# A change to a kernel

A Trainium2 kernel in Tile for eight cores. Each change is traced through the code before it is run; then its result is given, and at the end why.

## The inputs

From the reference program:

~~~python
kernel_name = 'mk_rec_standalone_d1_rec_r8_aebe8f'
_drawn_inputs = setup_float32
def setup_float32(seed: int=0):
    np.random.seed(seed)
    _w = jnp.asarray
    def _rec_inputs():
        import jax
        import jax.numpy as jnp
        _rk = jax.random.key(0)
        r_w_features = jax.random.uniform(jax.random.fold_in(_rk, 1), (1024, 5120), jnp.float32, 0.0, 1)
        r_b_features = jax.random.uniform(jax.random.fold_in(_rk, 2), (1024, 5120), jnp.float32, 0.0, 1)
        r_white_to_move = jax.random.uniform(jax.random.fold_in(_rk, 3), (1024, 1), jnp.float32, 0.0, 0.999707)
        return (r_w_features, r_b_features, r_white_to_move)
    r_w_features, r_b_features, r_white_to_move = _rec_inputs()
    def _L0_rec_setup():
        import jax, jax.numpy as jnp
        import numpy as np
        INPUT_LAYER_SIZE = 5120
        L1, L2, L3 = (256, 32, 32)
        key = jax.random.key(0)
        ks = jax.random.split(key, 12)
        B = 512
        w_features = jax.random.uniform(ks[0], (B, INPUT_LAYER_SIZE), dtype=jnp.float32)
        b_features = jax.random.uniform(ks[1], (B, INPUT_LAYER_SIZE), dtype=jnp.float32)
        white_to_move = jax.random.uniform(ks[2], (B, 1), dtype=jnp.float32)
        s_in = 1.0 / np.sqrt(INPUT_LAYER_SIZE)
        s1 = 1.0 / np.sqrt(2 * L1)
        s2 = 1.0 / np.sqrt(L2)
        s3 = 1.0 / np.sqrt(L3)
        W_in = jax.random.uniform(ks[3], (L1, INPUT_LAYER_SIZE), jnp.float32, -s_in, s_in)
        b_in = jax.random.uniform(ks[4], (L1,), jnp.float32, -s_in, s_in)
        W1 = jax.random.uniform(ks[5], (L2, 2 * L1), jnp.float32, -s1, s1)
        b1 = jax.random.uniform(ks[6], (L2,), jnp.float32, -s1, s1)
        W2 = jax.random.uniform(ks[7], (L3, L2), jnp.float32, -s2, s2)
        b2 = jax.random.uniform(ks[8], (L3,), jnp.float32, -s2, s2)
        W3 = jax.random.uniform(ks[9], (1, L3), jnp.float32, -s3, s3)
        b3 = jax.random.uniform(ks[10], (1,), jnp.float32, -s3, s3)
        return {'w_features': w_features, 'b_features': b_features, 'white_to_move': white_to_move, 'W_in': W_in, 'b_in': b_in, 'W1': W1, 'b1': b1, 'W2': W2, 'b2': b2, 'W3': W3, 'b3': b3}
    _L0_rec_all = _L0_rec_setup()
    _L0_rec_in = {k: v for k, v in _L0_rec_all.items() if k in ('W_in', 'b_in', 'W1', 'b1', 'W2', 'b2', 'W3', 'b3')}
    del _L0_rec_all
    return {'r_w_features': r_w_features, 'r_b_features': r_b_features, 'r_white_to_move': r_white_to_move, 'L0_rec_W_in': _L0_rec_in['W_in'], 'L0_rec_b_in': _L0_rec_in['b_in'], 'L0_rec_W1': _L0_rec_in['W1'], 'L0_rec_b1': _L0_rec_in['b1'], 'L0_rec_W2': _L0_rec_in['W2'], 'L0_rec_b2': _L0_rec_in['b2'], 'L0_rec_W3': _L0_rec_in['W3'], 'L0_rec_b3': _L0_rec_in['b3']}
def setup_float32(seed=0):
    import zlib
    import numpy as np
    out = dict(_drawn_inputs(seed))
    spreads = {}
    factors = {}
    for name, (base, spread) in spreads.items():
        noise = np.random.default_rng([zlib.crc32(name.encode()), seed]).standard_normal(out[name].shape)
        drawn = base * np.exp(spread * noise) if base else spread * noise
        out[name] = jnp.asarray(drawn.astype(out[name].dtype))
    for name, factor in factors.items():
        out[name] = (out[name] * factor).astype(out[name].dtype)
    return out
def setup_inputs():
    return {k: jnp.asarray(v).astype(jnp.bfloat16) for k, v in setup_float32(0).items()}
~~~

## The kernel

This version passes the check below.

~~~python
import concourse.bass as bass
import concourse.tile as tile
from concourse import mybir
from concourse.libnrt import (
    PhysicalAddress,
    get_dma_mask_from_physical,
    logical_to_physical_core_id,
)
from concourse.masks import make_identity
BF = mybir.dt.bfloat16
F32 = mybir.dt.float32
ALU = mybir.AluOpType
AF = mybir.ActivationFunctionType
POOL = mybir.EngineType.Pool
KG = ("core_b", "hbm")
PE = mybir.EngineType.PE
def input_shard_spec():
    return {
        "r_w_features": ("core_a", KG),
        "r_b_features": ("core_a", KG),
        "L0_rec_W_in": (None, KG),
    }
def _peer(arm, rank):
    first = arm.logical - arm.logical % 8
    return logical_to_physical_core_id(first + rank, arm.node_id_4 & 1, trn_type="TRN2")
def _pick(mask, taken, n):
    got = [e for e in range(16) if (mask >> e) & 1 and not (taken >> e) & 1][:n]
    assert len(got) == n
    return sum(1 << e for e in got)
def kernel(tc, ins, outs):
    nc = tc.nc
    feats = (ins["r_w_features"], ins["r_b_features"])
    W = ins["L0_rec_W_in"]
    t = ins["r_white_to_move"]
    out = outs[0]
    NB = 5
    NC = 8
    GROUPS = ((0, 1, 2), (3, 4), (5,), (6,))
    SEM = (0, 1, 2, 2)
    NG = 3
    QR = 16
    GR = [QR * len(cs) for cs in GROUPS]
    with (
        tc.sbuf_pool(name="sb", bufs=1) as sb,
        tc.psum_pool(name="acc", bufs=3) as acc,
        tc.psum_pool(name="ps", bufs=1) as ps,
        tc.manual_schedule(),
    ):
        def load(dst, src, eng=nc.sync):
            eng.dma_start(out=dst, in_=src.rearrange("r (a k) -> a r k", a=4))
        WN = [sb.tile([128, 1280], BF, name="WN0")] + [sb.tile([128, 640], BF, name=f"WN1{i}") for i in range(2)]
        FN = [[sb.tile([128, 640], BF, name=f"FN{c}_{x}") for x in range(2)] for c in range(NC)]
        WT = [sb.tile([128, NB, 128], F32, name=f"WT{h}") for h in range(2)]
        FT = [sb.tile([128, NB, 128], F32, name=f"FT{c}") for c in range(NC)]
        def load_w(h):
            if h == 0:
                load(WN[0][:], W[0:128])
            else:
                load(WN[1][:], W[128:192])
                load(WN[2][:], W[192:256])
        def load_f(c, eng=nc.sync, colours=(0, 1)):
            for x in colours:
                load(FN[c][x][:], feats[x][64 * c : 64 * c + 64], eng)
        load_w(0)
        load_f(0)
        load_w(1)
        load_f(1)
        load_f(2, colours=(0,))
        load_f(3, colours=(0,))
        for c in (4, 7, 5, 6):
            load_f(c)
        zer = sb.tile([128, 512], BF, name="zer")
        nc.vector.memset(zer[:], 0.0)
        ones = sb.tile([1, 256], BF, name="ones")
        nc.vector.memset(ones[:], 1.0)
        dump = sb.tile([1, 256], BF, name="dump")
        nc.scalar.activation(out=dump[:], in_=ones[:], func=AF.Copy)
        def warm(n, cols=256):
            wps = acc.tile([128, 256], F32, name="pa")
            for i in range(n):
                nc.tensor.matmul(wps[:, 0:cols], zer[:, 0:128], zer[:, 0:cols], start=True, stop=True)
        warm(13)
        rvL = [sb.tile([128, 4, 32], BF, name=f"rvL{i}") for i in range(2)]
        fin = sb.tile([1, 2, 512], BF, name="fin")
        hid = sb.tile([128, 4, 80], BF, name="hid")
        h2 = [hid[:, i] for i in range(2)]
        h3 = [hid[:, 2 + i] for i in range(2)]
        W1N = sb.tile([128, 512], BF, name="W1N")
        W1T = sb.tile([128, 4, 128], BF, name="W1T")
        W23 = sb.tile([128, 2, 128], BF, name="W23")
        W2T, W3T = W23[:, 0], W23[:, 1]
        nc.scalar.activation(out=W1T[:].rearrange("p m o -> p (m o)"), in_=zer[:], func=AF.Copy)
        nc.scalar.activation(out=W1N[:], in_=zer[:], func=AF.Copy)
        nc.scalar.activation(out=W23[:].rearrange("p m o -> p (m o)"), in_=zer[:, 0:256], func=AF.Copy)
        nil = sb.tile([128, 96], BF, name="nil")
        ident = sb.tile([128, 128], BF, name="ident")
        g = nc.gpsimd
        bin_ = sb.tile([128, 2], BF, name="bin")
        binr = sb.tile([1, 256], BF, name="binr")
        b1c = sb.tile([128, 1], BF, name="b1c")
        tcol = sb.tile([128, 1], BF, name="tcol")
        g.dma_start(out=binr[:], in_=ins["L0_rec_b_in"][:].unsqueeze(0))
        g.memset(b1c[:], 0.0)
        g.memset(tcol[:], 0.0)
        make_identity(nc, ident[:])
        g.memset(fin[:], 0.0)
        g.memset(hid[:], 0.0)
        g.memset(hid[32:33], 1.0)
        g.memset(nil[:], 0.0)
        nident = sb.tile([128, 128], BF, name="nident")
        nc.scalar.activation(out=nident[:], in_=ident[:], func=AF.Copy, scale=-1.0)
        hident = sb.tile([128, 128], BF, name="hident")
        nc.scalar.activation(out=hident[:], in_=ident[:], func=AF.Copy, scale=0.5)
        b4 = sb.tile([128, 2], F32, name="b4")
        tN = sb.tile([128, 2], BF, name="tN")
        tNf = sb.tile([128, 2], F32, name="tNf")
        tO = sb.tile([128, 80], F32, name="tO")
        tO2 = sb.tile([128, 32], F32, name="tO2")
        late = sb.tile([1, 2], BF, name="late")
        W2N = sb.tile([128, 128], BF, name="W2N")
        rv = [sb.tile([128, 4, 4 * n], BF, name=f"rv{i}") for i, n in enumerate(GR[:2])]
        rvG = sb.tile([128, 2, 4, 4 * QR], BF, name="rvG")
        rv += [rvG[:, n] for n in range(2)]
        load_f(2, g, (1,))
        load_f(3, g, (1,))
        pid = g.partition_id()
        half = (pid // 4) * 512
        tN_row = half + 448
        tq = t[bass.ds(half + (pid % 4) * 16, 7 * 64), :].rearrange("(c r) o -> c r o", r=64)
        with nc.allow_non_contiguous_dma(reason="112 rows"):
            g.dma_start(out=tcol[0:112, :], in_=tq[:, 0:16, :])
        with nc.allow_non_contiguous_dma(reason="32 biases"):
            g.dma_start(out=b1c[0:32, :], in_=ins["L0_rec_b1"][:].unsqueeze(1))
        with nc.allow_non_contiguous_dma(reason="64 rows"):
            g.dma_start(
                out=tN[:],
                in_=t[bass.ds(tN_row, 64), :].rearrange("(i u) o -> o i u", u=2).to_broadcast([4, 32, 2]),
            )
        g.memset(W2N[:], 0.0)
        def small_loads():
            nc.sync.dma_start(out=W1N[0:32], in_=ins["L0_rec_W1"][:, :])
            nc.sync.dma_start(out=W2N[0:32, 0:32], in_=ins["L0_rec_W2"][:, :])
            nc.sync.dma_start(out=W2T[32:33, 0:32], in_=ins["L0_rec_b2"][:].unsqueeze(0))
            with nc.allow_non_contiguous_dma(reason="32 weights"):
                nc.sync.dma_start(out=W3T[0:32, 0:1], in_=ins["L0_rec_W3"][:, :].rearrange("o k -> k o"))
            nc.sync.dma_start(out=W3T[32:33, 0:1], in_=ins["L0_rec_b3"][:].unsqueeze(0))
        small_loads()
        def tr_rows(dst, src, n=2):
            nc.vector.transpose(
                out=dst.rearrange("p b (i u) -> p u b i", u=n),
                in_=src.bitcast(F32).rearrange("p (u b j) -> p u b j", u=n, b=NB),
            )
        def tr_w(h):
            if h == 0:
                tr_rows(WT[0][:], WN[0][:], 4)
            else:
                for i in range(2):
                    tr_rows(WT[1][:, :, 64 * i : 64 * i + 64], WN[1 + i][:])
        def tr_f(c, colours=(0, 1)):
            for x in colours:
                tr_rows(FT[c][:, :, 64 * x : 64 * x + 64], FN[c][x][:])
        def bf_view(tile_):
            v = tile_[:].rearrange("p b r -> p (b r)").bitcast(BF)
            return v.rearrange("p (b r e) -> p b e r", b=NB, e=2)
        with tc.collective(
            replica_groups=[list(range(8))],
            shared_outs=[v[:] for v in rv[:2]] + [rvG[:]] + [v[:] for v in rvL] + [fin[:], nil[:]],
            sems=NG + 3,
        ) as cc:
            pa = {}
            fins = (fin[:, :, 0:320], fin[:, :, 320:512])
            def mm(c, h, colours=None):
                if (c, h) not in pa:
                    pa[c, h] = acc.tile([128, 256], F32, name="pa")
                wv, fv = bf_view(WT[h]), bf_view(FT[c])
                for cols in (slice(0, 128),) if colours is None else [slice(64 * x, 64 * x + 64) for x in colours]:
                    for k in range(2 * NB):
                        b, e = divmod(k, 2)
                        nc.tensor.matmul(pa[c, h][:, cols], wv[:, b, e], fv[:, b, e, cols], start=(k == 0), stop=(k == 2 * NB - 1))
            def engines(arm, r, dst, n, taken=0):
                return _pick(get_dma_mask_from_physical(_peer(arm, r), _peer(arm, dst)), taken, n)
            def to(arm, dst, mask, src, ap, sem):
                ph = PhysicalAddress.from_phys(_peer(arm, dst))
                return bass.RemoteDMATransfer(
                    dma_engine_mask=mask, srcs=[src], dsts=[bass.Dst(ap, rid=arm.pa.rid, pnc=ph.pnc, write_sem=sem.sem)]
                )
            def each_core(*sends):
                for arm in tc.SwitchCoreId([POOL], n=512):
                    for send in sends:
                        send(arm, arm.logical % 8)
            def send_group(gi):
                def send(arm, r):
                    A, me = divmod(r, 4)
                    taken, tr = 0, []
                    for d in range(4):
                        m = engines(arm, r, 4 * A + d, 4, taken)
                        taken |= m
                        src = E[gi][:, d].rearrange("p h x i -> p (h x i)")
                        tr.append(to(arm, 4 * A + d, m, src, rv[gi][:, me], cc.sems[SEM[gi]]))
                    cc.remote_dma_fused(tr)
                return send
            def got_groups(*gs):
                cc.wait_inc(cc.sems[SEM[gs[0]]], 16 * len(gs), acquire=[rvG[:] if gi > 1 else rv[gi][:] for gi in gs[:1]])
            def self_signals(*parts):
                def send(arm, r):
                    if r == 0:
                        return
                    me = PhysicalAddress.from_phys(_peer(arm, r)).pnc
                    m = engines(arm, r, r, 16)
                    for k in parts:
                        dst = bass.Dst(
                            nil[:, 16 * k + 16 : 16 * k + 32], rid=arm.pa.rid, pnc=me, write_sem=cc.sems[NG + 2].sem
                        )
                        cc.remote_dma_fused([bass.RemoteDMATransfer(dma_engine_mask=m, srcs=[nil[:, 0:16]], dsts=[dst])])
                return send
            def send_last(i):
                def send(arm, r):
                    A, me = divmod(r, 4)
                    taken, tr = 0, []
                    for d in range(4):
                        m = engines(arm, r, 4 * A + d, 4, taken)
                        taken |= m
                        tr.append(to(arm, 4 * A + d, m, EL[i][:, d], rvL[i][:, me], cc.sems[NG + i]))
                    cc.remote_dma_fused(tr)
                return send
            def got_last(i):
                cc.wait_inc(cc.sems[NG + i], 16, acquire=[rvL[i][:]])
            def send_y(i, y, chunks):
                def send(arm, r):
                    A, me = divmod(r, 4)
                    taken, tr = 0, []
                    for j, c in enumerate(chunks):
                        m = engines(arm, r, 0, 1, taken)
                        taken |= m
                        at = 64 * j + QR * me
                        tr.append(to(arm, 0, m, y[:, QR * j : QR * j + QR], fins[i][:, A, at : at + QR], cc.sems[NG + 2]))
                    cc.remote_dma_fused(tr)
                return send
            def got_y():
                cc.wait_inc(cc.sems[NG + 2], 8 * 8, acquire=[fin[:]])
            E = [sb.tile([128, 4, 2, 2, n], BF, name=f"E{i}") for i, n in enumerate(GR)]
            EL = [sb.tile([128, 4, 32], BF, name=f"EL{i}") for i in range(2)]
            def evac(c, h):
                if c == 7:
                    nc.scalar.activation(
                        out=EL[h][:].rearrange("p q (x i) -> p q x i", x=2),
                        in_=pa[c, h][:, 0:128].rearrange("p (x q i) -> p q x i", x=2, q=4),
                        func=AF.Copy,
                    )
                    return
                gi = [i for i, cs in enumerate(GROUPS) if c in cs][0]
                at = QR * GROUPS[gi].index(c)
                nc.scalar.activation(
                    out=E[gi][:, :, h, :, at : at + QR].rearrange("p q x i -> p x q i"),
                    in_=pa[c, h][:, 0:128].rearrange("p (x q i) -> p x q i", x=2, q=4),
                    func=AF.Identity,
                    bias=b4[:, h : h + 1],
                )
            NM = GR[2] + GR[3]
            NR = [GR[0] + GR[1], NM + QR]
            S0 = sb.tile([128, 4, NR[0]], F32, name="S0")
            S1 = [ps.tile([128, 2, NM], F32, name=f"S1{j}") for j in range(2)]
            S2 = ps.tile([128, 4, QR], F32, name="S2")
            s2 = [sb.tile([128, 2, 4 * GR[i]], F32, name=f"s2{i}") for i in range(2)]
            H1 = {}
            Y = [sb.tile([1, NR[i]], BF, name=f"y{i}") for i in range(2)]
            u0 = sb.tile([128, 2, NR[0]], F32, name="u0")
            d0 = sb.tile([128, 2, NR[0]], F32, name="d0")
            PART = [slice(0, GR[0]), slice(GR[0], NR[0])]
            Sv = S0[:].rearrange("p (h c) r -> p h c r", c=2)
            def add_pairs0(i, eng):
                eng.tensor_tensor(s2[i][:], rv[i][:, 0:2], rv[i][:, 2:4], ALU.add)
            def add0(i, eng):
                s2v = s2[i][:].rearrange("p s (x i) -> p s x i", x=4)
                eng.tensor_tensor(S0[:, :, PART[i]], s2v[:, 0], s2v[:, 1], ALU.add)
            def diff0(i):
                r = PART[i]
                nc.vector.tensor_tensor(d0[:, :, r], Sv[:, :, 0, r], Sv[:, :, 1, r], ALU.subtract)
            def mix0_scale(i):
                r = PART[i]
                wts = tO[:, r].unsqueeze(1).to_broadcast([128, 2, GR[i]])
                nc.vector.tensor_tensor(u0[:, :, r], d0[:, :, r], wts, ALU.mult)
            def mix0_add(i, x):
                r = PART[i]
                op = (ALU.add, ALU.subtract)[x]
                nc.vector.tensor_tensor(AM[0][:, 2 * x : 2 * x + 2, r], Sv[:, :, 1 - x, r], u0[:, :, r], op)
            def reduce1():
                for j, wts in enumerate(((ident, nident), (hident, hident))):
                    o = S1[j][:].rearrange("p h (n i) -> p n h i", n=2)
                    for x in range(2):
                        for s in range(4):
                            v = rvG[:, :, s].rearrange("p n (h x i) -> p n h x i", h=2, x=2)[:, :, :, x]
                            nc.tensor.matmul(o, wts[x][:], v, start=(x == 0 and s == 0), stop=(x == 1 and s == 3))
            def bias2():
                nc.tensor.matmul(
                    S2[:].rearrange("p (x h) i -> p x h i", x=2),
                    ident[:],
                    bin_[:].unsqueeze(1).unsqueeze(3).to_broadcast([128, 2, 2, QR]),
                    start=True,
                    stop=False,
                )
            def reduce2(h):
                o = S2[:].rearrange("p (x h) i -> p h x i", x=2)[:, h]
                for s in range(4):
                    v = rvL[h][:, s].rearrange("p (x i) -> p x i", x=2)
                    nc.tensor.matmul(o, ident[:], v, start=False, stop=(h == 1 and s == 3))
            def clip2():
                nc.vector.tensor_scalar(
                    H1[1][:, :, NM:], S2[:], 0.0, 1.0, ALU.max, ALU.min
                )
            AM = [sb.tile([128, 4, n], BF, name=f"a{i}") for i, n in enumerate((NR[0], NM))]
            for i in range(2):
                H1[i] = sb.tile([128, 4, NR[i]], BF, name=f"h1{i}")
            u1 = sb.tile([128, 2, NM], F32, name="u1")
            def mix1_scale():
                nc.vector.tensor_tensor(u1[:], S1[0][:], tO2[:].unsqueeze(1).to_broadcast([128, 2, NM]), ALU.mult)
            def mix1_add():
                nc.vector.tensor_tensor(AM[1][:, 0:2], S1[1][:], u1[:], ALU.add)
                nc.vector.tensor_tensor(AM[1][:, 2:4], S1[1][:], u1[:], ALU.subtract)
            def clip1(i):
                nc.vector.tensor_scalar(H1[i][:, :, 0 : (NR[0], NM)[i]], AM[i][:], 0.0, 1.0, ALU.max, ALU.min)
            def l1_bias(i):
                nc.tensor.matmul(
                    PL[i][0][:, 0 : NR[i]], ident[:], b1c[:].to_broadcast([128, NR[i]]), start=True, stop=False
                )
            def l1(i):
                for m in range(4):
                    nc.tensor.matmul(PL[i][0][:, 0 : NR[i]], W1T[:, m], H1[i][:, m], start=False, stop=(m == 3))
            def clip(i, layer):
                n = NR[i]
                dst = (h2, h3)[layer - 1][i][0:32, 0:n]
                nc.vector.tensor_scalar(dst, PL[i][layer - 1][0:32, 0:n], 0.0, 1.0, ALU.max, ALU.min)
            def l2(i):
                nc.tensor.matmul(PL[i][1][:, 0 : NR[i]], W2T, h2[i][:, 0 : NR[i]], start=True, stop=True)
            def l3(i):
                nc.tensor.matmul(PL[i][2][:, 0 : NR[i]], W3T, h3[i][:, 0 : NR[i]], start=True, stop=True)
            def ycopy(i):
                src = PL[i][2][0:1, 0 : NR[i]]
                nc.scalar.activation(out=Y[i][:], in_=src, func=AF.Copy)
            def spread_t():
                wp = acc.tile([128, 256], F32, name="pa")[:, 0:112]
                nc.tensor.matmul(wp, tcol[:].to_broadcast([128, 128]), ident[:, 0:112], start=True, stop=True)
                nc.scalar.activation(out=tO[:], in_=wp[:, 0:80], func=AF.Copy)
                nc.scalar.activation(out=tO2[:], in_=wp[:, 80:112], func=AF.Copy, bias=-0.5)
            def small_transposes():
                wp = acc.tile([128, 256], F32, name="pa")
                nc.tensor.matmul(wp[:, 128:160], W2N[:], ident[:, 0:32], start=True, stop=True)
                for m in range(4):
                    nc.tensor.matmul(
                        wp[:, 32 * m : 32 * m + 32], W1N[:, 128 * m : 128 * m + 128], ident[:, 0:32], start=True, stop=True
                    )
                w1 = wp[:, 0:128].rearrange("p (m o) -> p m o", m=4)
                nc.scalar.activation(out=W1T[:, :, 0:32], in_=w1, func=AF.Copy)
                nc.scalar.activation(out=W2T[0:32, 0:32], in_=wp[0:32, 128:160], func=AF.Copy)
            def add7(x):
                nc.vector.tensor_tensor(X7[x][:], FN[7][1 - x][:], p7[:], (ALU.add, ALU.subtract)[x])
            def tr7(x):
                tr_rows(FT[7][:, :, 64 * x : 64 * x + 64], X7[x][:])
            def scale7(u):
                k = slice(320 * u, 320 * u + 320)
                nc.scalar.activation(out=p7[:, k], in_=d7[:, k], func=AF.Copy, scale=tNf[:, u : u + 1])
            def bias_columns():
                wp = acc.tile([128, 256], F32, name="pa")[:, 0:2]
                for h in range(2):
                    nc.tensor.matmul(
                        wp[:, h : h + 1], binr[:, 128 * h : 128 * h + 128], ones[:, 0:1], start=True, stop=True
                    )
                nc.scalar.activation(out=bin_[:], in_=wp, func=AF.Copy)
                nc.scalar.activation(out=b4[:], in_=wp, func=AF.Copy, scale=0.25)
            d7 = sb.tile([128, 640], BF, name="d7")
            p7 = sb.tile([128, 640], BF, name="p7")
            X7 = [sb.tile([128, 640], BF, name=f"X7{x}") for x in range(2)]
            PLL = [ps.tile([128, 512], F32, name=f"PL{i}") for i in range(2)]
            PL = [[p[:, 128 * j : 128 * j + 128] for j in range(3)] for p in PLL]
            def chunk(c):
                for h in range(2):
                    mm(c, h)
                    evac(c, h)
            def by_colour(c):
                for x in range(2):
                    for h in range(2):
                        mm(c, h, (x,))
                for h in range(2):
                    evac(c, h)
            bias_columns()
            warm(4)
            warm(1, 128)
            bias2()
            warm(2)
            tr_w(0)
            tr_f(0)
            tr_w(1)
            mm(0, 0, (0, 1))
            evac(0, 0)
            mm(0, 1)
            evac(0, 1)
            tr_f(1)
            by_colour(1)
            tr_f(2, (1, 0))
            each_core(self_signals(0, 1, 2))
            mm(2, 0, (1, 0))
            evac(2, 0)
            mm(2, 1)
            evac(2, 1)
            tr_f(3)
            mm(3, 0, (0, 1))
            evac(3, 0)
            mm(3, 1)
            evac(3, 1)
            spread_t()
            nc.scalar.activation(out=tNf[:], in_=tN[:], func=AF.Copy)
            tr_f(4)
            nc.vector.tensor_tensor(d7[:], FN[7][0][:], FN[7][1][:], ALU.subtract)
            tr_f(5)
            for h in range(2):
                mm(4, h)
                evac(4, h)
                scale7(h)
            nc.gpsimd.tensor_copy(late[:], FN[5][0][0:1, 0:2])
            each_core(send_group(0), send_group(1))
            got_groups(0)
            add_pairs0(0, nc.gpsimd)
            add0(0, nc.gpsimd)
            by_colour(5)
            tr_f(6)
            add7(0)
            add7(1)
            tr7(0)
            tr7(1)
            by_colour(6)
            by_colour(7)
            each_core(self_signals(3), send_group(2), send_group(3), send_last(0), send_last(1))
            small_transposes()
            got_groups(1)
            add_pairs0(1, nc.vector)
            diff0(0)
            add0(1, nc.vector)
            mix0_scale(0)
            diff0(1)
            mix0_add(0, 0)
            mix0_scale(1)
            mix0_add(0, 1)
            mix0_add(1, 0)
            mix0_add(1, 1)
            got_groups(2, 3)
            got_last(0)
            got_last(1)
            reduce1()
            mix1_scale()
            clip1(0)
            mix1_add()
            reduce2(0)
            for i in range(2):
                l1_bias(i)
            reduce2(1)
            l1(0)
            clip1(1)
            clip2()
            l1(1)
            clip(0, 1)
            l2(0)
            clip(1, 1)
            l2(1)
            clip(0, 2)
            l3(0)
            ycopy(0)
            clip(1, 2)
            l3(1)
            ycopy(1)
            each_core(send_y(0, Y[0], GROUPS[0] + GROUPS[1]), send_y(1, Y[1], GROUPS[2] + GROUPS[3] + (7,)))
            got_y()
        nc.sync.dma_start(out=out[:, :].rearrange("(a r) o -> o a r", a=2), in_=fin[:])
~~~

## The check

Each version is built for the chip and then run in the instruction-level simulator with its race detector on. The run must end, and the outputs must be finite and agree with the reference within bounds. A version can fail by a data race, a semaphore race, a deadlock, NaN or inf, wrong values, a read of memory that it has not written, or a refusal by the build. The simulator fills memory that was never written with NaN and refuses most reads of bytes that still belong to an earlier tile. Tile gives a tile its slot at its first write; tiles of one tag take their slots in the order in which the code first writes them, while other ready work may be reordered; a deadlock over slots is found when the kernel is built.

## Change 1, to the kernel above

~~~diff
--- before.py
+++ after.py
@@ -98,10 +98,10 @@
         bin_ = sb.tile([128, 2], BF, name="bin")
         binr = sb.tile([1, 256], BF, name="binr")
         b1c = sb.tile([128, 1], BF, name="b1c")
-        tcol = sb.tile([128, 1], BF, name="tcol")
+        trow = sb.tile([128, 176], BF, name="trow")
+        allone = sb.tile([128, 128], BF, name="allone")
         g.dma_start(out=binr[:], in_=ins["L0_rec_b_in"][:].unsqueeze(0))
         g.memset(b1c[:], 0.0)
-        g.memset(tcol[:], 0.0)
         make_identity(nc, ident[:])
         g.memset(fin[:], 0.0)
         g.memset(hid[:], 0.0)
@@ -112,7 +112,6 @@
         hident = sb.tile([128, 128], BF, name="hident")
         nc.scalar.activation(out=hident[:], in_=ident[:], func=AF.Copy, scale=0.5)
         b4 = sb.tile([128, 2], F32, name="b4")
-        tN = sb.tile([128, 2], BF, name="tN")
         tNf = sb.tile([128, 2], F32, name="tNf")
         tO = sb.tile([128, 80], F32, name="tO")
         tO2 = sb.tile([128, 32], F32, name="tO2")
@@ -127,15 +126,10 @@
         half = (pid // 4) * 512
         tN_row = half + 448
         tq = t[bass.ds(half + (pid % 4) * 16, 7 * 64), :].rearrange("(c r) o -> c r o", r=64)
-        with nc.allow_non_contiguous_dma(reason="112 rows"):
-            g.dma_start(out=tcol[0:112, :], in_=tq[:, 0:16, :])
-        with nc.allow_non_contiguous_dma(reason="32 biases"):
-            g.dma_start(out=b1c[0:32, :], in_=ins["L0_rec_b1"][:].unsqueeze(1))
-        with nc.allow_non_contiguous_dma(reason="64 rows"):
-            g.dma_start(
-                out=tN[:],
-                in_=t[bass.ds(tN_row, 64), :].rearrange("(i u) o -> o i u", u=2).to_broadcast([4, 32, 2]),
-            )
+        g.memset(trow[:], 0.0)
+        g.memset(allone[:], 1.0)
+        g.dma_start(out=trow[0:1, 0:112].rearrange("p (c r) -> p c r", c=7), in_=tq[:, 0:16, :].rearrange("c r o -> o c r"))
+        g.dma_start(out=trow[0:1, 112:176], in_=t[bass.ds(tN_row, 64), :].rearrange("r o -> o r"))
         g.memset(W2N[:], 0.0)
         def small_loads():
             nc.sync.dma_start(out=W1N[0:32], in_=ins["L0_rec_W1"][:, :])
@@ -143,6 +137,8 @@
             nc.sync.dma_start(out=W2T[32:33, 0:32], in_=ins["L0_rec_b2"][:].unsqueeze(0))
             with nc.allow_non_contiguous_dma(reason="32 weights"):
                 nc.sync.dma_start(out=W3T[0:32, 0:1], in_=ins["L0_rec_W3"][:, :].rearrange("o k -> k o"))
+            with nc.allow_non_contiguous_dma(reason="32 biases"):
+                nc.sync.dma_start(out=b1c[0:32, :], in_=ins["L0_rec_b1"][:].unsqueeze(1))
             nc.sync.dma_start(out=W3T[32:33, 0:1], in_=ins["L0_rec_b3"][:].unsqueeze(0))
         small_loads()
         def tr_rows(dst, src, n=2):
@@ -338,8 +334,13 @@
                 src = PL[i][2][0:1, 0 : NR[i]]
                 nc.scalar.activation(out=Y[i][:], in_=src, func=AF.Copy)
             def spread_t():
-                wp = acc.tile([128, 256], F32, name="pa")[:, 0:112]
-                nc.tensor.matmul(wp, tcol[:].to_broadcast([128, 128]), ident[:, 0:112], start=True, stop=True)
+                wp = acc.tile([128, 256], F32, name="pa")[:, 0:114]
+                for u in range(2):
+                    pairs = trow[:, 112:176].rearrange("p (i u) -> p u i", u=2)[:, u]
+                    wts = pairs.unsqueeze(1).to_broadcast([128, 4, 32])
+                    nc.tensor.matmul(wp[:, 112 + u : 113 + u], wts, allone[:, 0:1], start=True, stop=True)
+                nc.tensor.matmul(wp[:, 0:112], allone[:], trow[:, 0:112], start=True, stop=True)
+                nc.scalar.activation(out=tNf[:], in_=wp[:, 112:114], func=AF.Copy)
                 nc.scalar.activation(out=tO[:], in_=wp[:, 0:80], func=AF.Copy)
                 nc.scalar.activation(out=tO2[:], in_=wp[:, 80:112], func=AF.Copy, bias=-0.5)
             def small_transposes():
@@ -397,7 +398,6 @@
             tr_f(1)
             by_colour(1)
             tr_f(2, (1, 0))
-            each_core(self_signals(0, 1, 2))
             mm(2, 0, (1, 0))
             evac(2, 0)
             mm(2, 1)
@@ -408,7 +408,6 @@
             mm(3, 1)
             evac(3, 1)
             spread_t()
-            nc.scalar.activation(out=tNf[:], in_=tN[:], func=AF.Copy)
             tr_f(4)
             nc.vector.tensor_tensor(d7[:], FN[7][0][:], FN[7][1][:], ALU.subtract)
             tr_f(5)
@@ -417,7 +416,7 @@
                 evac(4, h)
                 scale7(h)
             nc.gpsimd.tensor_copy(late[:], FN[5][0][0:1, 0:2])
-            each_core(send_group(0), send_group(1))
+            each_core(send_group(0), send_group(1), self_signals(0, 1, 2))
             got_groups(0)
             add_pairs0(0, nc.gpsimd)
             add0(0, nc.gpsimd)
~~~

### Trace

1. The hunks, in order.
 a. `tcol` [128,1] gives way to `trow` [128,176] BF and `allone` [128,128] BF; the `tcol` memset goes.
 b. `tN` [128,2] BF goes.
 c. The Pool DMAs into `tcol`, `b1c` and `tN` go. Two Pool memsets (`trow`, `allone`) and two Pool DMAs into row 0 of `trow`, columns 0:112 and 112:176, come in.
 d. The `b1c[0:32]` load moves to `nc.sync` inside `small_loads`.
 e. `spread_t` uses columns 0:114 of one "pa" PSUM tile, issues three matmuls, and writes `tNf` from PSUM.
 f. `each_core(self_signals(0, 1, 2))` after `tr_f(2, (1, 0))` goes.
 g. The `tNf` copy from `tN` goes.
 h. `self_signals(0, 1, 2)` is appended to the arm that holds `send_group(0), send_group(1)`; it touches `cc.sems[5]` and `nil`.

2. Removed names. `tcol` was read only in `spread_t`, and `tN` only by the removed `tNf` copy. `tN_row` and `tq` survive and are still defined above their uses. `b4`, `tO` and `tO2` keep their definitions. No stale name remains. SBUF growth is 352 + 256 bytes less a few, which is small.

3. Does the first new DMA carry the same values? `tq` starts at `half + (pid % 4) * 16`, spans 448 rows, and is viewed as (7, 64, 1). `tq[:, 0:16, :].rearrange("c r o -> o c r")` has shape [1,7,16]; the destination `trow[0:1, 0:112]` viewed "p c r" is [1,7,16]. For pid 0, element (0,0) is row 0 into column 0; (3,5) is row 197 into column 53; (6,15) is row 399 into column 111. For pid 7 the start is 512+48=560 and the last row is 560+384+15=959, inside 1024. The old `tcol` partition index was 16c+r as well, so column n now holds what partition n held.

4. Is the non-contiguous guard needed, now that it is gone? `t` has one column, so rows are adjacent elements and the innermost dimension r steps by 1 in DRAM and in SBUF. For the second DMA, `"r o -> o r"` gives [1,64] with step 1 on both sides. Its rows are `half + 448` to `half + 511`, at most 1023. Both sides have contiguous last dimensions, so the missing guard has nothing to refuse. The partition comes from dimension 0 on the SBUF side, of size 1, and later dimensions stay inside row 0, as the Trainium skill's SBUF page requires.

5. Who writes `trow` before it is read? `g.memset(trow[:], 0.0)` covers all 128 partitions and 176 columns; the two DMAs then overwrite row 0. The DMAs overlap the memset's bytes, so Tile orders them behind it with a semaphore; they are disjoint from each other (0:112 and 112:176). Matmuls with K=128 read every partition, and rows 1 to 127 are zeros rather than NaN. `allone` is written whole by its memset. Closed by those two memsets.

6. The main matmul: `nc.tensor.matmul(wp[:, 0:112], allone[:], trow[:, 0:112], ...)`. Element [m,n] is the sum over k of 1 × trow[k,n], which is trow[0,n]. Before, it was the sum of tcol[k]·ident[k,n], which is tcol[n]. The values agree. `tO` takes columns 0:80 and `tO2` 80:112 with bias -0.5, unchanged.

7. The column matmuls. `pairs` is [128,32] with step 2 at offset 112+u; `pairs.unsqueeze(1).to_broadcast([128, 4, 32])` has free dimensions [0,4],[2,32], so the stationary operand has 128 columns. Output partition m receives trow[0, 112 + 2·(m mod 32) + u]: m=0,u=0 gives column 112; m=33,u=1 gives 115; m=127,u=1 gives 175, the last. The old `tN` held, at partition 32o+i and column u, row `tN_row` + 2i + u. These match. One bf16 value times 1 plus zeros is exact in fp32, so `tNf` is the same number.

8. Is a two-dimensional free pattern legal as the stationary operand? The Trainium skill's SBUF page describes an operand as one start address with step and count pairs, every later dimension stepping along the partition; a step of 0 and a step of 2 fit that. Partition dimension 0 steps one row. The column count is 128, and the moving operand `allone[:, 0:1]` has one column with K=128 on both sides, both BF. The output [128,1] has 128 partitions and one column. The builder's own shape check for a three-dimensional `lhsT` is not in the printed lines; it remains the least certain operand, although product-of-free-dimensions is 128 under any ordinary reading.

9. Does the third matmul's `start=True` destroy columns 112 and 113? The three outputs share one 2 KiB bank, 114·4=456 bytes. The Trainium skill's PSUM page states that the first-matmul flag clears written-bits over the bank, not data, and unwritten bytes keep their old data, readable by ScalarE. No later matmul accumulates into the columns, so the bit loss has no effect. The order of the first two is likewise harmless. ScalarE reads after all three by Tile's tracking of the tile, and the bank is not shared with another live tile. The suspicion closes on that data-retention rule.

10. PSUM slots. `spread_t` still takes exactly one "pa" tile from `bufs=3`, and its readers are three ScalarE instructions issued straight after. The next tile of the tag that needs the slot waits on them; they wait only on the matmuls, which wait on `trow`. The Pool DMAs for `trow` sit behind memsets and feature loads, none of which waits on PE. No cycle.

11. `tNf` readers. `scale7(u)` reads `tNf[:, u : u + 1]` during chunk 4, after `spread_t()` in program order. Both are ScalarE; Tile tracks the write and read. `d7` and `p7` are untouched.

12. `b1c` on the sync queue. `g.memset(b1c[:], 0.0)` is earlier in the program than `small_loads()`, so the DMA waits for Pool. Its 4th position behind the `W2N` load adds a wait for `g.memset(W2N[:], 0.0)`; Pool reaches that memset without waiting on sync beyond nothing in `small_loads`. The reader `l1_bias` comes much later and is ordered by the tile. The scattered destination is inside its `allow_non_contiguous_dma`.

13. Self signals: counts. `got_y` waits for 8·8=64 on `sems[5]`. On core 0, eight senders each give 5 + 3 one-engine transfers, 64. On cores 1 to 7, `engines(arm, r, r, 16)` gives 16 increments per part and four parts give 64. Parts 0, 1, 2 now follow the group sends and part 3 is still in the later arm. The total and the sole wait are unchanged, and no other wait consumes `sems[5]`.

14. Could the later position create a race or a hang? Destinations are `nil` 16:32, 32:48, 48:64, then 64:80, disjoint from the source 0:16 and unread by anything. `g.memset(nil[:], 0.0)` precedes them. The signals need nothing from peers' waits, and `got_y` is after every part on the Pool queue. The group sends before them depend on `E[0]`, `E[1]` evacuations, which do not depend on `sems[5]`.

15. Arm capacity. The enlarged arm issues 4+4+3=11 transfers; the unchanged later arm issues 1+16=17 under the same `n=512`. The masks of a self signal are used in a separate fused call, so `taken` is not shared. Nothing exceeds what another arm already carries.

16. Weighing. Values, bounds, initialisation, counts and waits all close. The riskiest new access is the broadcast stationary operand `wts`, whose result shares a bank with a later `start=True`; the data-retention rule and the 128-column product close it. The residual risk is an unseen build check on that operand. The forecast is a pass.

Verdict before the run: it passes the check (chance of passing: 84 in 100).

### Result

The version was refused by the build.

~~~text
AssertionError: matmul: the stationary operand (lhsT) lowers to [[176, 128], [0, 4], [2, 32]], which must be a [K, M] pattern with exactly one free dimension (got 3 dims including the partition dim); slice or rearrange lhsT so its free dims merge (the compiler back end: "RHS AP can only have one free dimension")
~~~

## Trying a fix

The message refuses the `lhsT` of a matmul: `[[176, 128], [0, 4], [2, 32]]` has two free dimensions and only one is allowed. That is `wts` in `spread_t`. `trow` has rows of 176 elements, `pairs` takes every second one of columns 112:176, giving [2, 32], and `pairs.unsqueeze(1).to_broadcast([128, 4, 32])` puts [0, 4] in front. Steps 0 and 2 cannot merge, so step 8's product of 128 columns is not enough. A repair can supply 128 stationary columns at one step. Copying both repeated patterns once into a contiguous tile does this and leaves the two Pool DMAs and all three matmuls in place. Other stationary operands, such as `allone[:]` and the slices of `W1N`, `W2N` and `binr`, have one free dimension already.

~~~diff
--- before.py
+++ after.py
@@ -336,8 +336,13 @@
             def spread_t():
                 wp = acc.tile([128, 256], F32, name="pa")[:, 0:114]
+                pairs = trow[:, 112:176].rearrange("p (i u) -> p u i", u=2)
+                tw = sb.tile([128, 2, 128], BF, name="tw")
+                nc.scalar.activation(
+                    out=tw[:].rearrange("p u (o i) -> p u o i", o=4),
+                    in_=pairs.unsqueeze(2).to_broadcast([128, 2, 4, 32]),
+                    func=AF.Copy,
+                )
                 for u in range(2):
-                    pairs = trow[:, 112:176].rearrange("p (i u) -> p u i", u=2)[:, u]
-                    wts = pairs.unsqueeze(1).to_broadcast([128, 4, 32])
-                    nc.tensor.matmul(wp[:, 112 + u : 113 + u], wts, allone[:, 0:1], start=True, stop=True)
+                    nc.tensor.matmul(wp[:, 112 + u : 113 + u], tw[:, u], allone[:, 0:1], start=True, stop=True)
                 nc.tensor.matmul(wp[:, 0:112], allone[:], trow[:, 0:112], start=True, stop=True)
                 nc.scalar.activation(out=tNf[:], in_=wp[:, 112:114], func=AF.Copy)
~~~

`tw[:, u]` is 128 adjacent columns, one free dimension, and column 32o+i holds `trow` column 112+2i+u, so `tNf` keeps its values. The copy reads only bytes written by the memset and the DMA, and its three free dimensions match those `evac` already uses. It adds 512 bytes per partition and a ScalarE wait on `trow`, which no PE work holds back. The remaining risk is a fault hidden behind the build stop, such as the moved self signals. Chance of passing: 85 in 100.

The patched version passed the check.

The pass confirms that the contiguous stationary operand is accepted and that outputs, counts and order hold in the simulator; the patched version was not run on a chip. It cures the fault for the check. It gives up the direct read of `trow`: the two column matmuls now also wait for a ScalarE copy, and `tw` takes 512 bytes per partition. The moved self signals had no run of their own.

## Why change 1 failed

The deciding rule comes from the message: `lhsT` must be a [K, M] pattern with exactly one free dimension. Two free dimensions with counts above 1, as here, merge only when the outer step equals inner step times inner count. For `wts` that would be 2 × 32 = 64, and the outer step is 0. Before the change, `tcol[:].to_broadcast([128, 128])` had one free dimension, and `tNf` came from `tN` without a matmul.

On a chip. The build refuses this version, so no program exists and nothing reaches a chip.

The trace in hindsight. Step 8 went wrong. It named the right operand, then wrote that "a step of 0 and a step of 2 fit that" and that "product-of-free-dimensions is 128 under any ordinary reading". The SBUF page's step and count pairs describe operands in general; the step assumed, unchecked, that the stationary operand may use several free dimensions. The printed code gave a hint: the other stationary operands have one free dimension, while multi-dimensional patterns such as `bin_` in `bias2` and `v` in `reduce1` are moving operands. That is a hint, not the rule.

Step 12 misplaces the `b1c` load: it is the fifth of the six loads in `small_loads`, the third behind the `W2N` load; its conclusion does not depend on that.

Step 14 is wrong that `got_y` stands on the Pool queue: `cc.wait_inc` as called here executes nothing and holds no engine, and this core's later accesses to `fin`, here the output DMA, wait for the count. The moved signals still hang on no `wait_inc` count, so the step's conclusion stands, and the patched version passed with them in their later place.

To carry over. When a change gives a matmul a new stationary operand, write its steps and counts and check that everything after the partition dimension merges into a single free dimension; a step-0 repeat in front of a strided run does not merge.
